# A change to a kernel

A Trainium2 kernel in raw Bass for eight cores. Each change is traced through the code before it is run; then its result is given, and at the end why.

## The inputs

From the reference program:

~~~python
kernel_name = 'mk_prb_d1_jaxref_1024_2ffdf8'
def setup_inputs(seed: int = 0):
    np.random.seed(seed)
    _w = jnp.asarray
    def _L0_attn_setup():
        import jax, jax.numpy as jnp
        import numpy as np
        D_MODEL = 1024
        D_STATE = 128
        D_CONV = 4
        EXPAND = 2
        HEADDIM = 64
        D_INNER = EXPAND * D_MODEL
        NHEADS = D_INNER // HEADDIM
        CONV_DIM = D_INNER + 2 * D_STATE
        D_IN_PROJ = 2 * D_INNER + 2 * D_STATE + NHEADS
        EPS = 1e-05
        B, L = (2, 4096)
        key = jax.random.key(seed)
        ks = jax.random.split(key, 8)
        return {'x': jax.random.normal(ks[0], (B, L, D_MODEL), dtype=jnp.float32), 'in_proj_w': jax.random.normal(ks[1], (D_MODEL, D_IN_PROJ), dtype=jnp.float32) * 0.02, 'conv_w': jax.random.normal(ks[2], (D_CONV, CONV_DIM), dtype=jnp.float32) * 0.2, 'conv_b': jnp.zeros((CONV_DIM,), dtype=jnp.float32), 'norm_w': jnp.ones((D_INNER,), dtype=jnp.float32), 'out_proj_w': jax.random.normal(ks[3], (D_INNER, D_MODEL), dtype=jnp.float32) * 0.02, 'dt_bias': jax.random.normal(ks[4], (NHEADS,), dtype=jnp.float32) * 0.1, 'A_log': jax.random.normal(ks[5], (NHEADS,), dtype=jnp.float32) * 0.1, 'D': jnp.ones((NHEADS,), dtype=jnp.float32)}
    _L0_attn_in = _L0_attn_setup()
    def _L0_ffn_setup():
        import jax, jax.numpy as jnp
        import numpy as np
        NUM_EXPERTS = 8
        TOP_K = 2
        N_EMBD = 1024
        B, T = (4, 2048)
        key = jax.random.key(seed)
        k_x, k_g, k_e = jax.random.split(key, 3)
        x = jax.random.normal(k_x, (B, T, N_EMBD), dtype=jnp.float32)
        scale = 1.0 / np.sqrt(N_EMBD)
        gate_w = jax.random.uniform(k_g, (NUM_EXPERTS, N_EMBD), dtype=jnp.float32, minval=-scale, maxval=scale)
        expert_w = jax.random.uniform(k_e, (NUM_EXPERTS, N_EMBD, N_EMBD), dtype=jnp.float32, minval=-scale, maxval=scale)
        return {'x': x, 'gate_w': gate_w, 'expert_w': expert_w}
    _L0_ffn_in = _L0_ffn_setup()
    _d = {
        "L0_attn_x": _L0_attn_in["x"],
        "L0_attn_in_proj_w": _L0_attn_in["in_proj_w"],
        "L0_attn_conv_w": _L0_attn_in["conv_w"],
        "L0_attn_conv_b": _L0_attn_in["conv_b"],
        "L0_attn_norm_w": _L0_attn_in["norm_w"],
        "L0_attn_out_proj_w": _L0_attn_in["out_proj_w"],
        "L0_attn_dt_bias": _L0_attn_in["dt_bias"],
        "L0_attn_A_log": _L0_attn_in["A_log"],
        "L0_attn_D": _L0_attn_in["D"],
        "L0_ffn_gate_w": _L0_ffn_in["gate_w"],
        "L0_ffn_expert_w": _L0_ffn_in["expert_w"],
    }
    _x0 = _d["L0_attn_x"]
    _d["L0_attn_x"] = jax.random.normal(jax.random.fold_in(jax.random.key(seed), 1), (8, 2048, 1024), dtype=_x0.dtype)
    del _x0
    return _d
~~~

## The kernel

This version passes the check below. Parts that the changes do not touch are left out, as marked.

~~~python
import numpy as np
import ml_dtypes
import concourse.bass as bass
import concourse.mybir as mybir
from concourse.bass_utils import run_bass_kernel_spmd
from contextlib import ExitStack
F32 = mybir.dt.float32
BF16 = mybir.dt.bfloat16
U32 = mybir.dt.uint32
I32 = mybir.dt.int32
BF = ml_dtypes.bfloat16
AF = mybir.ActivationFunctionType
ALU = mybir.AluOpType
AX = mybir.AxisListType
L = 2048
D = 1024
DI = 2048
NH = 32
HP = 64
NCH = 16
NK = 8
NE = 8
NSLOT = 39
# ... lines 24 to 27 left out
XT_AFTER = [25, 27, 29, 31]
NXU = 36
# ... lines 30 to 35 stand in the diff
C_DTB = 106
C_ALOG = 138
# ... lines 38 to 48 left out
C_END = 771
B_ID = 0
B_LTS = 128
B_ONE = 256
# ... lines 53 to 59 left out
class Ring:
# ... lines 61 to 63 left out
    def add(self, key):
        self.of[key] = self.n
        self.n += 1
def transpose_uses():
    r = Ring()
# ... lines 69 to 80 stand in the diff
        if s in G_AFTER:
            r.add(("g", G_AFTER.index(s)))
        if s in BT_AFTER:
            r.add(("bt", BT_AFTER.index(s)))
        if s in XT_AFTER:
            r.add(("xt", XT_AFTER.index(s)))
    return r
def build_nc():
# ... lines 89 to 93 left out
    di("x", [L, D], F32)
    di("wx", [18, 128, NK * 128], F32)
    di("wz", [4, 128, NK * 512], F32)
    di("wdg", [128, NK * 40], F32)
    di("wo", [16, 128, D], F32)
    di("we", [NE, 128, NK * D], F32)
    di("cf", [128, C_END], F32)
    di("cb", [128, B_END], BF16)
    out = nc.dram_tensor("out", [L, D], F32, kind="ExternalOutput").ap()
    xnd = nc.dram_tensor("xnd", [L, D], BF16, kind="Internal").ap()
    ysd = nc.dram_tensor("ysd", [NSLOT * 128, D], BF16, kind="Internal").ap()
    sxd = nc.dram_tensor("sxd", [DI, L], BF16, kind="Internal").ap()
    szd = nc.dram_tensor("szd", [NCH, 128, DI], BF16, kind="Internal").ap()
    tp = transpose_uses()
    with ExitStack() as top:
        E = top.enter_context
        def sem(name):
            return E(nc.semaphore(name))
        cf_ld = sem("cf_ld")
        id_ld = sem("id_ld")
        cb_ld = sem("cb_ld")
# ... lines 115 to 120 stand in the diff
        rstd = sem("rstd")
        nbias = sem("nbias")
# ... lines 123 to 133 left out
        sx_st = [sem("sx_st%d" % i) for i in range(4)]
        bt_tr = sem("bt_tr")
# ... lines 136 to 142 stand in the diff
        dt_sp = sem("dt_sp")
        dt_a = sem("dt_a")
        seg_mm = sem("seg_mm")
# ... lines 146 to 148 left out
        top_dlt = sem("top_dlt")
        top_exp = sem("top_exp")
# ... lines 151 to 165 left out
        e_mm = sem("e_mm")
# ... lines 167 to 169 left out
        wo_cast = sem("wo_cast")
        xf_ld = [sem("xf_ld%d" % i) for i in range(3)]
        x_tr = sem("x_tr")
# ... lines 173 to 196 left out
        def at(name, cols, dt, off):
            return nc.alloc_sbuf_tensor_at(name, [128, cols], dt, offset=off)
        o = base
        CF = at("CF", C_END, F32, o)
        o += C_END * 4 + 56
        o = (o + 63) // 64 * 64
        CB = at("CB", B_END, BF16, o)
# ... lines 204 to 244 left out
        BGO = o
# ... lines 246 to 248 left out
        ZST = [at("ZST%d" % i, 512, BF16, BGO + 6144 + i * 1024)
               for i in range(2)]
        o += L * 4
        XNO = o
        XN = at("XN", NK * L, BF16, XNO)
# ... lines 254 to 280 left out
        ANEG = at("ANEG", NH, F32, r + 1792)
# ... lines 282 to 287 left out
        DLT = at("DLT", NCH, F32, r + 1472)
# ... lines 289 to 304 left out
        HOTP = [at("HOTP%d" % i, D, BF16, room(3, 5 + i)) for i in range(2)]
        HOTV = [at("HOTV%d" % i, 8 * 200, BF16, room(1 + i, 5))
                for i in range(2)]
        p = o
# ... lines 309 to 314 stand in the diff
        p += 16384
        XB = [at("XB%d" % i, 1028, BF16, p + i * 2080) for i in range(2)]
# ... lines 317 to 322 left out
        ZST += [at("ZST%d" % i, 512, BF16, p + (i - 2) * 1024)
# ... lines 324 to 340 left out
        XF = rooms("XF", 3, 2 * DI, BF16, [WZO])
        SX = rooms("SX", 2, DI, BF16, SXO)
        SZ = rooms("SZ", 3, DI, BF16)
        DTX = rooms("DTX", 2, DI, BF16, [DTXO, XSTO])
        XD = rooms("XD", 2, DI, BF16)
        XC = rooms("XC", NXC, D, F32)
        U = rooms("U", NXC, D, BF16)
        S = rooms("S", 2, DI, BF16)
        YB, T1, T2, SQJ = [rooms(n, 1, DI, BF16)[0]
# ... lines 350 to 353 left out
        PA = E(nc.psum_tensor([128, 2048], F32))
        PT = E(nc.psum_tensor([128, 1024], F32))
        PZ = E(nc.psum_tensor([128, 1024], F32))
        PTB = PT[:].bitcast(BF16)
        ident = CB[:, B_ID:B_ID + 128]
        def v3(ap, a):
            return ap.rearrange("p (a b) -> p a b", a=a)
# ... lines 361 to 371 left out
        def read_out(key):
# ... lines 373 to 377 left out
            if kind == "rank":
# ... lines 379 to 394 left out
        def wt_of(ft):
            return ft % NWT, ft // NWT + 1
# ... lines 397 to 407 stand in the diff
                return BFM[:, half * D:(half + 1) * D]
            if ft == 1:
                return CFM[:, half * D:(half + 1) * D]
            return SXF[sx_no[n] % 4][:]
        def prog_sync(e):
# ... lines 413 to 421 left out
                            in_=SXF[m % 4][:]).then_inc(sx_st[m % 4], 16)
            def store_z(u):
# ... lines 424 to 430 stand in the diff
                for u in range(NZU - 4, NZU):
                    z_stored(e, u)
            def store_tokens(c):
                e.wait_ge(xn_act, c + 1)
                e.dma_start(out=xnd[c * 128:(c + 1) * 128, :], in_=XNT[c][:]
                            ).then_inc(xnd_st, 16)
# ... lines 437 to 439 left out
            for c in range(1, NCH):
                tokens(c)
# ... lines 442 to 452 stand in the diff
            for u in range(z_after(NXU - 1), NZU):
                store_z(u)
            def out_weights(kt):
                if kt == 0:
                    e.wait_ge(z_mm, NZU)
                if kt >= 2:
                    e.wait_ge(wo_cast, kt - 1)
                e.dma_start(out=WOS[kt % 2][:], in_=d["wo"][kt]
                            ).then_inc(wo_ld[kt % 2], 16)
            def slot_out(s):
                b = s % 2
# ... lines 464 to 484 stand in the diff
                if c == 0:
                    e.wait_ge(e_mm, NSLOT)
                if c >= 3:
                    e.wait_ge(gate, c - 2)
                e.dma_start(out=SZ[b][:], in_=szd[c]).then_inc(sz_ld[b], 16)
# ... lines 490 to 500 left out
            def last_out():
                c = NCH - 1
                b = c % NXC
                for j in range(2):
                    sl = slice(j * 512, j * 512 + 512)
                    e.wait_ge(fin, NCH + j)
                    e.dma_start(out=out[c * 128:(c + 1) * 128, sl],
                                in_=XC[b][:, sl]).then_inc(out_st[b], 16)
# ... lines 509 to 533 stand in the diff
            for b in range(NXC):
                extra = 1 if b == (NCH - 1) % NXC else 0
                e.wait_ge(out_st[b], 16 * ((NCH - 1 - b) // NXC + 1 + extra))
        def prog_gpsimd(e):
            def proj_weights(ft):
                b, nth = wt_of(ft)
                if ft >= NWT:
                    e.wait_ge(xh_mm, 2 * (ft - NWT) + 2)
                e.dma_start(out=WT[b][:], in_=d["wx"][ft]
                            ).then_inc(wt_ld[b], 16)
# ... lines 544 to 551 stand in the diff
                            ).then_inc(we_ld, 16)
            def expert(i):
                for k in range(NK):
                    expert_row(i, k)
            def rstd_of(c):
                e.wait_ge(ln_st, c + 1)
                e.tensor_scalar(RSTD[:, c:c + 1], MV[:, 2 * c + 1:2 * c + 2],
                                EPS, None, ALU.add).then_inc(rstd, 1)
# ... lines 560 to 580 left out
            e.memset(HALO[:], 0.0).then_inc(zero, 1)
            e.memset(MHALF[:], -0.5).then_inc(mhalf, 1)
# ... lines 583 to 595 stand in the diff
                    proj_weights(0)
                if c == 12:
# ... lines 598 to 605 stand in the diff
            e.wait_ge(xn_act, NCH)
            for n in range(NXU + 1):
                if n >= 1:
                    e.wait_ge(xh_mm, n)
                if n % 2 == 0 and NWT <= n // 2 + 3 < 18:
                    proj_weights(n // 2 + 3)
                if n == 3:
# ... lines 613 to 631 stand in the diff
                    slot_in(0)
                    slot_in(1)
            for s in range(2, NSLOT):
# ... lines 635 to 646 left out
            def add_second(c):
                b = c % NXC
                e.wait_ge(y1_ld[b], 16 * (c // NXC + 1))
                e.indirect_dma_start(
# ... lines 651 to 653 left out
                    compute_op=ALU.add).then_inc(y2_add[b], 16)
# ... lines 655 to 657 left out
            for c in range(NCH):
                e.wait_ge(ssq, c + 1)
                e.tensor_scalar(RMS[:, c:c + 1], SS[:, c:c + 1], EPS, None,
                                ALU.add).then_inc(ms_eps, 1)
# ... lines 662 to 668 left out
        def prog_tensor(e):
            def xn_transpose(c):
                e.wait_ge(xn_act, c + 1)
                if c == 0:
                    e.wait_ge(id_ld, 16)
                tp_wait(e, ("xn", c))
                dst = tpb(("xn", c), True)
                for k in range(NK):
                    li = e.transpose(dst[:, k * 128:(k + 1) * 128],
                                     XNT[c][:, k * 128:(k + 1) * 128], ident)
                li.then_inc(xn_tr, 1)
            def dt_gate(c):
                e.wait_ge(xn_ev, c + 1)
                if c == 0:
                    e.wait_ge(wdg_ld, 16)
                o_ = 1024 + c // 8 * 512 + c % 8 * 40
                dst = PA[:, o_:o_ + 40]
                for k in range(NK):
                    li = e.matmul(dst, XN[:, k * L + c * 128:
                                          k * L + (c + 1) * 128],
                                  WDG[:, k * 40:(k + 1) * 40],
                                  start=(k == 0), stop=(k == NK - 1))
                li.then_inc(dl_mm, 1)
            def x_proj(n):
# ... lines 693 to 698 stand in the diff
                    e.wait_ge(acc0, n - 1)
                for k in range(NK):
                    for j in range(2):
                        li = e.matmul(
                            PA[:, (n % 2) * 1024 + j * 512:
                               (n % 2) * 1024 + (j + 1) * 512],
                            WT[b][:, k * 128:(k + 1) * 128],
                            XN[:, k * L + half * D + j * 512:
                               k * L + half * D + (j + 1) * 512],
                            start=(k == 0), stop=(k == NK - 1))
# ... lines 709 to 725 stand in the diff
                e.matmul(tpb(("seg", 0)), CF[:, C_MSEG:C_MSEG + 128], DTA[:],
                         start=True, stop=True).then_inc(seg_mm, 1)
                tp_wait(e, ("seg", 1))
                dst = tpb(("seg", 1))
                e.matmul(dst[:, 0:480], CF[:, C_MAFT:C_MAFT + 128],
                         DTA[:, 0:480], start=True, stop=False)
                e.matmul(dst[:, 0:480], CF[:, C_MMID:C_MMID + 128],
                         DTA[:, 32:512], start=False, stop=True
                         ).then_inc(seg_mm, 1)
            def ranks():
                e.wait_ge(cb_ld, 16)
                e.wait_ge(sel, 1)
                tp_wait(e, ("rank", 0))
                dst = tpb(("rank", 0))
                e.matmul(dst[:, 0:128], CB[:, B_LTS:B_LTS + 128], MSUM[:],
                         start=True, stop=False)
                for c in range(NCH - 1):
                    m = NCH - 1 - c
                    e.matmul(v3(dst[:, (c + 1) * 8:128], m),
                             CB[:, B_ONE:B_ONE + 128],
                             mid(MSUM[:, c * 8:(c + 1) * 8], m, 8),
                             start=False, stop=(c == NCH - 2))
                for c in range(NCH):
                    li = e.matmul(dst[:, 128:136], CB[:, B_ONE:B_ONE + 128],
                                  MSUM[:, c * 8:(c + 1) * 8],
                                  start=(c == 0), stop=(c == NCH - 1))
                li.then_inc(rank_mm, 1)
            def slot_ids(g):
                if g == 0:
                    tp_wait(e, ("ids", 0))
                dst = tpb(("ids", 0))[:, 0:200]
                e.wait_ge(hot, g + 1)
                for i in range(8):
                    li = e.matmul(dst, HOTP[g % 2][:, i * 128:(i + 1) * 128],
                                  HOTV[g % 2][:, i * 200:(i + 1) * 200],
# ... lines 761 to 788 stand in the diff
                for j in range(4):
                    c = 4 * q4 + j
                    li = e.matmul(dst[:, j * 128:(j + 1) * 128],
# ... lines 792 to 794 left out
                li.then_inc(g_mm, 1)
            def b_transpose(i):
                tp_wait(e, ("bt", i))
                dst = tpb(("bt", i), True)
                for j in range(8):
                    c = 8 * i + j
                    li = e.transpose(dst[:, j * 128:(j + 1) * 128],
                                     BFM[:, c * 128:(c + 1) * 128], ident)
# ... lines 803 to 809 stand in the diff
                else:
                    if c == 2:
                        e.wait_ge(st_ev, NSLOT)
# ... lines 813 to 816 left out
                for j in range(8):
                    o_ = (h * 8 + j) * 256 + c % 2 * 128
                    li = e.transpose(dst[:, j * 128:(j + 1) * 128],
                                     XF[b][:, o_:o_ + 128], ident)
                li.then_inc(x_tr, 1)
            def slot_transpose(s):
# ... lines 823 to 825 left out
                for k in range(NK):
                    li = e.transpose(dst[:, k * 128:(k + 1) * 128],
                                     XST[s % 3][:, k * 128:(k + 1) * 128],
                                     ident)
                li.then_inc(st_tr, 1)
            def slot_expert(s):
                if s == 0:
                    e.wait_ge(we_ld, 16 * NK * NE)
# ... lines 834 to 843 left out
                for k in range(NK):
                    for j in range(2):
                        li = e.matmul(
# ... lines 847 to 857 left out
                li.then_inc(e_mm, 1)
# ... lines 859 to 873 left out
            def p_half(c, h):
                e.wait_ge(dtx, c + 1)
                if c == 0 and h == 0:
                    e.wait_ge(e_ev, NSLOT)
# ... lines 878 to 880 left out
                for j in range(2):
                    if c > 0:
                        o_ = h * 1024 + j * 512
# ... lines 884 to 886 left out
                for j in range(2):
                    o_ = h * 1024 + j * 512
                    li = e.matmul(PA[:, j * 512:(j + 1) * 512],
# ... lines 890 to 892 left out
                li.then_inc(p_mm, 1)
            def y_half(c, h):
# ... lines 895 to 897 left out
                if c == 0 and h == 0:
                    e.wait_ge(dtx, 1)
                    e.wait_ge(e_ev, NSLOT - 1)
# ... lines 901 to 903 left out
                for j in range(2):
                    if c > 0:
                        o_ = h * 1024 + j * 512
# ... lines 907 to 910 left out
                for j in range(2):
                    o_ = h * 1024 + j * 512
                    li = e.matmul(PA[:, 1024 + j * 512:1536 + j * 512],
# ... lines 914 to 916 left out
                li.then_inc(y_mm, 1)
            def y_transpose(c):
# ... lines 919 to 922 left out
                for k in range(16):
                    li = e.transpose(PTB[:, k * 128:(k + 1) * 128],
                                     GG[c % 2][:, k * 128:(k + 1) * 128],
                                     ident)
                    if k % 8 == 7:
                        li.then_inc(yt_tr, 1)
            def out_proj(c):
                if c == 0:
                    e.wait_ge(z_ev, NZU)
                    e.wait_ge(wo_cast, 16)
# ... lines 933 to 938 left out
                for k, j in order:
# ... lines 940 to 944 left out
                    li = e.matmul(PZ[:, j * 512:(j + 1) * 512],
# ... lines 946 to 949 left out
                    if c == NCH - 1 and k == 15:
                        li.then_inc(o_mm, 1)
                if c < NCH - 1:
                    li.then_inc(o_mm, 1)
# ... lines 954 to 971 left out
        def prog_scalar(e):
# ... lines 973 to 978 left out
            def x_out(n):
                ft, half = unit(n)
                b = n % 2
                ps = PA[:, b * 1024:(b + 1) * 1024]
# ... lines 983 to 995 left out
                e.activation(ACC[b][:], ps, AF.Identity,
                             scale=CF[:, C_CW + ft * 4:C_CW + ft * 4 + 1],
                             bias=CF[:, C_CB + ft:C_CB + ft + 1]
                             ).then_inc(acc0, 1)
            def x_silu(n):
# ... lines 1001 to 1003 left out
                    e.wait_ge(sx_st[m % 4], 16 * (m // 4))
                e.activation(silu_out(n), ACC[n % 2][:], AF.Silu
# ... lines 1006 to 1016 stand in the diff
                src = v3(PA[:, 1024 + h * 512:1344 + h * 512], 8)
# ... lines 1018 to 1021 left out
            e.wait_ge(zero, 1)
# ... lines 1023 to 1032 stand in the diff
            for n in range(NXU + 1):
                if n < NXU:
# ... lines 1035 to 1056 stand in the diff
                                 ).then_inc(seg_exp, 1)
                    e.wait_ge(seg_mm, 2)
                    e.activation(WST[:, 0:480], tpb(("seg", 1))[:, 0:480],
                                 AF.Exp).then_inc(wst_ev, 1)
            def out_weight(kt):
                e.wait_ge(wo_ld[kt % 2], 16 * (kt // 2 + 1))
                e.activation(WOUT[:, kt * D:(kt + 1) * D], WOS[kt % 2][:],
                             AF.Identity, scale=CF[:, C_NW + kt:C_NW + kt + 1]
                             ).then_inc(wo_cast, 1)
            def slot_t_out(s):
# ... lines 1067 to 1069 left out
                else:
                    e.wait_ge(e_mm, s - 1)
                e.copy(XTT[s % 2][:], tpb(("slot", s), True)
                       ).then_inc(st_ev, 1)
            def sx_out(c, h):
                e.wait_ge(x_tr, 2 * c + h + 1)
# ... lines 1076 to 1084 left out
            for u in range(z_after(NXU - 1), NZU):
                z_out(u)
            for s in range(NSLOT):
                if s + 1 < NSLOT:
                    slot_t_out(s + 1)
                if s + 1 in XT_AFTER:
                    i = XT_AFTER.index(s + 1)
# ... lines 1092 to 1094 left out
            def y_out(c, h):
# ... lines 1096 to 1098 left out
                e.copy(YB[:, h * 1024:(h + 1) * 1024],
                       PA[:, 1024:2048]).then_inc(yb_ev, 1)
# ... lines 1101 to 1125 left out
        def prog_vector(e):
# ... lines 1127 to 1133 left out
            def x_conv(n):
# ... lines 1135 to 1138 left out
                for t in range(1, 4):
                    if t > 1:
                        e.drain()
                    li = e.scalar_tensor_tensor(
                        ACC[b][:], XB[b][:, 4 - t:1028 - t],
                        CF[:, C_CW + ft * 4 + t:C_CW + ft * 4 + t + 1],
                        ACC[b][:], ALU.mult, ALU.add)
                li.then_inc(conv, 1)
            def xn_out(c):
                e.wait_ge(xn_tr, c + 1)
                e.tensor_copy(v3(XN[:], NK)[:, :, c * 128:(c + 1) * 128],
                              v3(tpb(("xn", c), True), NK)
                              ).then_inc(xn_ev, 1)
            def first_of(m, mask):
# ... lines 1153 to 1156 left out
                e.tensor_tensor(v3(PRI[:], NCH), v3(EQ[:], NCH),
                                mid(CF[:, C_IOTR:C_IOTR + 8], NCH, 8),
# ... lines 1159 to 1162 left out
                e.tensor_tensor(v3(mask, NCH), v3(PRI[:], NCH),
                                inner(MXP[:], NCH, 8), ALU.is_equal)
# ... lines 1165 to 1172 stand in the diff
                e.scalar_tensor_tensor(DTE[:], DTR[:], -1.0, DTR[:],
                                       ALU.mult, ALU.max).then_inc(dt_abs, 1)
            def top_two():
# ... lines 1176 to 1179 left out
                e.scalar_tensor_tensor(LG2[:], M1[:], -3e38, LOG[:],
                                       ALU.mult, ALU.add)
# ... lines 1182 to 1185 left out
                e.tensor_tensor(DLT[:], TOP2[:], TOP1[:], ALU.subtract
                                ).then_inc(top_dlt, 1)
                first_of(LG2[:], M2[:])
# ... lines 1189 to 1194 stand in the diff
                e.drain()
                e.tensor_tensor(v3(DTA[:], NCH), v3(DTF[:], NCH),
                                mid(ANEG[:], NCH, NH), ALU.mult
                                ).then_inc(dt_a, 1)
                e.wait_ge(top_exp, 1)
                e.tensor_scalar(TOP1[:], DLT[:], 1.0, None, ALU.add)
# ... lines 1201 to 1203 left out
                e.tensor_tensor(W12[:, 16:32], DLT[:], W12[:, 0:16], ALU.mult)
# ... lines 1205 to 1216 left out
            def positions():
                e.wait_ge(rank_mm, 1)
                ps = tpb(("rank", 0))
                e.tensor_copy(NCNT[:], ps[:, 128:136])
                e.drain()
                e.tensor_tensor(v3(CMP[:, 0:128], 8), inner(NCNT[:], 8, 16),
                                mid(CF[:, C_J128:C_J128 + 16], 8, 16),
                                ALU.is_gt)
                e.drain()
                e.reduce_sum(SLT[:], v3(CMP[:, 0:128], 8), axis=AX.X)
                e.drain()
                e.tensor_tensor(v3(CMP[:, 0:64], 8), mid(SLT[:], 8, 8),
                                v3(CF[:, C_LT8:C_LT8 + 64], 8), ALU.mult)
                e.drain()
                e.reduce_sum(SBAS[:], v3(CMP[:, 0:64], 8), axis=AX.X)
                e.drain()
                e.tensor_tensor(SINC[:], SBAS[:], SLT[:], ALU.add)
                e.tensor_scalar(SBAS[:], SBAS[:], 128.0, None, ALU.mult)
                e.drain()
                e.tensor_tensor(v3(POS[:], NCH), v3(ps[:, 0:128], NCH),
                                mid(SBAS[:], NCH, 8), ALU.add
                                ).then_inc(rank_ev, 1)
                e.drain()
                e.tensor_tensor(M1[:], M1[:], POS[:], ALU.mult)
                e.tensor_tensor(M2[:], M2[:], POS[:], ALU.mult)
                e.drain()
                e.reduce_sum(POSF[:, 0:16], v3(M1[:], NCH), axis=AX.X)
                e.reduce_sum(POSF[:, 16:32], v3(M2[:], NCH), axis=AX.X)
                e.drain()
                e.tensor_copy(PU1[:], POSF[:, 0:16])
                e.tensor_copy(PU2[:], POSF[:, 16:32])
                e.tensor_tensor(v3(CMP[:], 40), mid(SINC[:], 40, 8),
                                inner(CF[:, C_IOTS:C_IOTS + 40], 40, 8),
                                ALU.is_le)
                e.drain()
                e.reduce_sum(ESF[:, 0:40], v3(CMP[:], 40)[:, :, 0:7],
                             axis=AX.X)
                e.drain()
                e.tensor_scalar(ESI[:, 0:40], ESF[:, 0:40], float(D),
                                None, ALU.mult).then_inc(route, 1)
            def one_hot(g):
                i8 = slice(g * 8, (g + 1) * 8)
                e.drain()
                e.tensor_tensor(v3(CMP[:], 8), inner(POSF[:, i8], 8, 40),
                                mid(CF[:, C_J128S:C_J128S + 40], 8, 40),
                                ALU.is_ge)
                e.drain()
                e.reduce_sum(SLOT[:, i8], v3(CMP[:], 8), axis=AX.X)
                e.drain()
                e.scalar_tensor_tensor(OFFS[:, i8], SLOT[:, i8], -128.0,
                                       POSF[:, i8], ALU.mult, ALU.add)
                e.tensor_tensor(v3(HIT[:], 8), inner(SLOT[:, i8], 8, 40),
                                mid(CF[:, C_IOTS:C_IOTS + 40], 8, 40),
                                ALU.is_equal)
                if g >= 2:
                    e.wait_ge(ids_mm, g - 1)
                e.drain()
                e.tensor_tensor(v3(HOTP[g % 2][:], 8),
                                inner(OFFS[:, i8], 8, 128),
                                mid(CB[:, B_IOT:B_IOT + 128], 8, 128),
                                ALU.is_equal)
                hv = v3(HOTV[g % 2][:], 8)
                e.tensor_scalar(hv[:, :, 0:40], v3(HIT[:], 8),
                                CF[:, C_IOTP:C_IOTP + 1], None, ALU.mult)
                c0 = C_CHK + (g % 2) * 8
                e.tensor_tensor(hv[:, :, 40:80], v3(HIT[:], 8),
                                inner(CF[:, c0:c0 + 8], 8, 40), ALU.mult)
                for i, part in enumerate((WHI, WMID, WLO)):
                    li = e.tensor_tensor(
                        hv[:, :, 80 + i * 40:120 + i * 40], v3(HIT[:], 8),
                        inner(part[:, i8], 8, 40), ALU.mult)
                li.then_inc(hot, 1)
            def ids_out():
# ... lines 1290 to 1294 left out
                e.scalar_tensor_tensor(IDF[:], ps[:, 40:80], 128.0, IDF[:],
                                       ALU.mult, ALU.add)
                e.tensor_tensor(WSL[:], WSL[:], ps[:, 120:160], ALU.add)
                e.drain()
                e.tensor_copy(IDX[:], IDF[:]).then_inc(ids_ev, 1)
                e.tensor_tensor(WSL[:], WSL[:], ps[:, 160:200], ALU.add
                                ).then_inc(ids_ev, 1)
# ... lines 1302 to 1328 stand in the diff
                if q4 == 0:
                    for i in range(4):
                        e.wait_ge(sx_st[i], 16 * 8)
                    for u in range(NZU - 4, NZU):
                        z_stored(e, u)
# ... lines 1334 to 1341 left out
            def slot_out(s):
                e.wait_ge(e_mm, s + 1)
                if s >= 2:
                    e.wait_ge(ys_st[s % 2], 16 * (s // 2))
                e.tensor_scalar(YST[s % 2][:],
                                PA[:, (s % 2) * 1024:(s % 2 + 1) * 1024],
                                WSL[:, s:s + 1], None, ALU.mult
                                ).then_inc(e_ev, 1)
            def decay_x(c):
                e.wait_ge(sx_ev, 2 * c + 2)
                if c == 1:
                    e.wait_ge(st_tr, NSLOT)
                if c >= 2:
                    e.wait_ge(y_mm, 2 * (c - 1))
                e.tensor_tensor(v3(DTX[c % 2][:], HP), v3(SX[c % 2][:], HP),
                                mid(DTER[:, c * NH:(c + 1) * NH], HP, NH),
                                ALU.mult).then_inc(dtx, 1)
            def skip_x(c):
                if c == 0:
                    e.wait_ge(e_mm, NSLOT)
                e.tensor_tensor(v3(XD[c % 2][:], HP), v3(SX[c % 2][:], HP),
                                mid(DVB[:], HP, NH), ALU.mult
                                ).then_inc(xd, 1)
            def state_new(c, h):
                e.wait_ge(p_mm, 2 * c + h + 1)
                sl = slice(h * 1024, (h + 1) * 1024)
# ... lines 1368 to 1371 left out
            def decay_y(c, h):
                e.wait_ge(yb_ev, 2 * c + h + 1)
                sl = slice(h * 1024, (h + 1) * 1024)
# ... lines 1375 to 1403 left out
            def last_residual():
# ... lines 1405 to 1408 left out
                for j in range(2):
                    sl = slice(j * 512, j * 512 + 512)
# ... lines 1411 to 1458 left out
def _consts(conv_w, conv_b, norm_w, dt_bias, a_log, dvec):
    pm = _perm()
# ... lines 1461 to 1467 left out
    cf[:, C_ALOG:C_ALOG + NH] = a_log[None]
    cf[:, C_DV:C_DV + NH] = dvec[None]
# ... lines 1470 to 1472 left out
    cf[:, C_LT8:C_LT8 + 64] = (b < a).reshape(-1)
# ... lines 1474 to 1490 left out
def make_inputs(L0_attn_x, L0_attn_in_proj_w, L0_attn_conv_w, L0_attn_conv_b,
# ... lines 1492 to 1496 left out
    pm = _perm()
    wi = f32(L0_attn_in_proj_w)
    def tiles(w, n, f):
        return np.ascontiguousarray(
            w.reshape(NK, 128, n, f).transpose(2, 1, 0, 3)
            .reshape(n, 128, NK * f))
    wxbc = np.concatenate([wi[:, 2 * DI:2 * DI + 256], wi[:, DI:2 * DI][:, pm]],
# ... lines 1504 to 1514 stand in the diff
                                .reshape(16, 128, D)),
        we=np.ascontiguousarray(we.reshape(NE, NK, 128, D).transpose(0, 2, 1, 3)
                                .reshape(NE, 128, NK * D)),
# ... lines 1518 to 1525 left out
~~~

## The check

Each version is built for the chip and then run in the instruction-level simulator with its race detector on. The run must end, and the outputs must be finite and agree with the reference within bounds. A version can fail by a data race, a semaphore race, a deadlock, NaN or inf, wrong values, a read of memory that it has not written, or a refusal by the build. The simulator fills memory that was never written with NaN and refuses most reads of bytes that still belong to an earlier tile.

## Change 1, to the kernel above

~~~diff
--- before.py
+++ after.py
@@ -30,6 +30,10 @@
 NZU = 64
 NZL = 6
 NWT = 4
+N_RANK = 9
+N_SEG = 13
+HOT_AT = [15, 17, 20, 22]
+IDS_AT = [18, 20, 23, 25]
 C_CW = 0
 C_CB = 72
 C_NW = 90
@@ -69,12 +73,12 @@
     for c in range(NCH):
         r.add(("xn", c))
     for n in range(NXU):
-        if n == 11:
+        if n == N_RANK:
+            r.add(("rank", 0))
+        if n == N_SEG:
             r.add(("seg", 0))
             r.add(("seg", 1))
-        if n == 12:
-            r.add(("rank", 0))
-        if n == 15:
+        if n == IDS_AT[0]:
             r.add(("ids", 0))
     for s in range(NSLOT):
         r.add(("slot", s))
@@ -115,6 +119,7 @@
         wdg_ld = sem("wdg_ld")
         wt_ld = [sem("wt_ld%d" % i) for i in range(NWT)]
         wz_ld = [sem("wz_ld%d" % i) for i in range(2)]
+        wq_ld = [sem("wq_ld%d" % i) for i in range(4)]
         we_ld = sem("we_ld")
         x_ld = [sem("x_ld%d" % i) for i in range(NCH)]
         ln_st = sem("ln_st")
@@ -136,7 +141,7 @@
         bt_ev = sem("bt_ev")
         z_mm = sem("z_mm")
         z_ev = sem("z_ev")
-        z0_st = [sem("z0_st%d" % i) for i in range(4)]
+        z0_st = [sem("z0_st%d" % i) for i in range(8)]
         z_st = [sem("z_st%d" % i) for i in range(4)]
         a_neg = sem("a_neg")
         dt_abs = sem("dt_abs")
@@ -309,6 +314,7 @@
         XSTO = p
         XST = [at("XST%d" % i, D, BF16, p + i * 2048) for i in range(3)]
         SXF.append(at("SXF3", D, BF16, p + 4096))
+        ZSTX = [at("ZSTX%d" % i, 512, BF16, p + i * 1024) for i in range(4)]
         p += 3 * 2048
         WZO = p
         WZ = [at("WZ%d" % i, NK * 512, BF16, p + i * 8192) for i in range(2)]
@@ -397,11 +403,19 @@
         def xf_of(p):
             b = 0 if p < 2 else (p - 1) % 3
             return b, (p + 1 if p < 2 else (p - 2) // 3 + (3 if b == 0 else 1))
+        def z_buf(u):
+            if u < NCH:
+                return (ZST + ZSTX)[u % 8]
+            return ZST[u % 4]
         def z_stored(e, u):
             if u < NCH:
-                e.wait_ge(z0_st[u % 4], 16 * (u // 4 + 1))
+                e.wait_ge(z0_st[u % 8], 16 * (u // 8 + 1))
             else:
                 e.wait_ge(z_st[u % 4], 16 * ((u - NCH) // 4 + 1))
+        def z_bank(u):
+            if u == 2 or u == 3:
+                return PA[:, (u - 2) * 512:(u - 1) * 512]
+            return PZ[:, u % 2 * 512:(u % 2 + 1) * 512]
         def silu_out(n):
             ft, half = unit(n)
             if ft == 0:
@@ -424,7 +438,7 @@
                 blk, c = u // 16, u % 16
                 e.wait_ge(z_ev, u + 1)
                 e.dma_start(out=szd[c, :, blk * 512:(blk + 1) * 512],
-                            in_=ZST[u % 4][:]).then_inc(z_st[u % 4], 16)
+                            in_=z_buf(u)[:]).then_inc(z_st[u % 4], 16)
             def all_stored():
                 for i in range(4):
                     e.wait_ge(sx_st[i], 16 * 8)
@@ -442,11 +456,11 @@
             e.dma_start(out=CF[:], in_=d["cf"]).then_inc(cf_ld, 16)
             e.dma_start(out=CB[:, 128:], in_=d["cb"][:, 128:]
                         ).then_inc(cb_ld, 16)
-            for c in range(NCH):
-                store_tokens(c)
             for n in range(NXU + 1):
                 if n >= 1 and n - 1 in sx_no:
                     store_x(n - 1)
+                if n < NCH:
+                    store_tokens(n)
                 if n < NXU:
                     for u in range(z_after(n - 1), z_after(n)):
                         store_z(u)
@@ -464,21 +478,22 @@
                 e.wait_ge(e_ev, s + 1)
                 e.dma_start(out=ysd[s * 128:(s + 1) * 128, :], in_=YST[b][:]
                             ).then_inc(ys_st[b], 16)
-            def pair_x(p):
+            def pair_x(p, j):
                 b, nth = xf_of(p)
-                if p == 0:
-                    all_stored()
-                    e.wait_ge(wo_cast, 16)
-                if p == 2:
-                    e.wait_ge(e_mm, NSLOT)
-                if p == 1:
-                    e.wait_ge(x_tr, 4)
-                if p >= 4:
-                    e.wait_ge(x_tr, 4 * p - 8)
+                if j == 0:
+                    if p == 0:
+                        all_stored()
+                        e.wait_ge(wo_cast, 16)
+                    if p == 2:
+                        e.wait_ge(e_mm, NSLOT)
+                    if p == 1:
+                        e.wait_ge(x_tr, 4)
+                    if p >= 4:
+                        e.wait_ge(x_tr, 4 * p - 8)
                 e.dma_start(
-                    out=v3(XF[b][:], 16),
+                    out=v3(XF[b][:], 16)[:, 4 * j:4 * j + 4, :],
                     in_=sxd.rearrange("(a q) t -> q a t", q=128)[
-                        :, :, p * 256:(p + 1) * 256]
+                        :, 4 * j:4 * j + 4, p * 256:(p + 1) * 256]
                 ).then_inc(xf_ld[b], 16)
             def chunk_z(c):
                 b = c % 3
@@ -509,25 +524,30 @@
             for s in range(NSLOT):
                 if s < 16:
                     out_weights(s)
-                if s == 20:
-                    pair_x(0)
-                if s == 33:
-                    pair_x(1)
+                if 19 <= s < 23:
+                    pair_x(0, s - 19)
+                if 32 <= s < 36:
+                    pair_x(1, s - 32)
                 slot_out(s)
             chunk_z(0)
-            pair_x(2)
+            for j in range(4):
+                pair_x(2, j)
             chunk_z(1)
             chunk_res(0)
             chunk_z(2)
             chunk_res(1)
-            pair_x(3)
+            for j in range(4):
+                pair_x(3, j)
             for c in range(NCH):
                 if c + 3 < NCH:
                     chunk_z(c + 3)
-                if c % 2 == 0 and 4 <= c // 2 + 3 < NCH // 2:
-                    pair_x(c // 2 + 3)
+                j = c % 2 * 2
+                if 4 <= c // 2 + 3 < NCH // 2:
+                    pair_x(c // 2 + 3, j)
                 if c >= 1:
                     chunk_out(c - 1)
+                if 4 <= c // 2 + 3 < NCH // 2:
+                    pair_x(c // 2 + 3, j + 1)
                 if c + 2 < NCH:
                     chunk_res(c + 2)
             last_out()
@@ -544,8 +564,13 @@
             def z_weights(blk):
                 if blk >= 2:
                     e.wait_ge(z_mm, 16 * (blk - 1))
-                e.dma_start(out=WZ[blk % 2][:], in_=d["wz"][blk]
+                e.dma_start(out=WZ[blk % 2][:], in_=d["wz"][blk],
+                            max_dma_last_dim=4096
                             ).then_inc(wz_ld[blk % 2], 16)
+            def z_quarter(q):
+                sl = slice(q * 1024, (q + 1) * 1024)
+                e.dma_start(out=WZ[0][:, sl], in_=d["wz"][0][:, sl]
+                            ).then_inc(wq_ld[q], 16)
             def expert_row(i, k):
                 e.dma_start(out=WE[k][:, i * D:(i + 1) * D],
                             in_=d["we"][i][:, k * D:(k + 1) * D]
@@ -583,13 +608,14 @@
             e.wait_ge(mhalf, 1)
             def store_z(u):
                 e.wait_ge(z_ev, u + 1)
-                e.dma_start(out=szd[u, :, 0:512], in_=ZST[u % 4][:]
-                            ).then_inc(z0_st[u % 4], 16)
+                e.dma_start(out=szd[u, :, 0:512], in_=z_buf(u)[:]
+                            ).then_inc(z0_st[u % 8], 16)
             e.dma_start(out=WDG[:], in_=d["wdg"]).then_inc(wdg_ld, 16)
-            z_weights(0)
+            for q in range(4):
+                z_quarter(q)
             for c in range(NCH):
-                if c >= 5:
-                    store_z(c - 5)
+                if c >= 7:
+                    store_z(c - 7)
                 rstd_of(c)
                 shift_of(c)
                 if c == 8:
@@ -598,8 +624,8 @@
                     z_weights(1)
                 if c == 14:
                     proj_weights(1)
-            for u in range(NCH - 5, NCH):
-                if u == NCH - 3:
+            for u in range(NCH - 7, NCH):
+                if u == NCH - 5:
                     proj_weights(2)
                     proj_weights(3)
                 store_z(u)
@@ -613,19 +639,23 @@
                     z_weights(2)
                 if n == 15:
                     z_weights(3)
-                if n == 16:
+                if n == 17:
                     e.wait_ge(xn_tr, NCH)
                     e.wait_ge(xnd_st, 16 * NCH)
-                if n == 22:
+                if n == 27:
                     e.wait_ge(dec, 1)
                     e.wait_ge(ids_ev, 2)
-                if n < 28:
-                    i = (0, 1, 2, 3, 7, 6, 5)[n // 4]
-                    expert_row(i, n % 4 * 2)
-                    expert_row(i, n % 4 * 2 + 1)
-                if n == 28 or n == 29:
-                    expert_row(4, 2 * n - 52)
-                    expert_row(4, 2 * n - 51)
+                if n < 25 and n != 16:
+                    m = n - (n > 16)
+                    i = (0, 1, 2, 3, 7, 6)[m // 4]
+                    expert_row(i, m % 4 * 2)
+                    expert_row(i, m % 4 * 2 + 1)
+                if 27 <= n < 31:
+                    expert_row(5, 2 * n - 54)
+                    expert_row(5, 2 * n - 53)
+                if n == 31 or n == 33:
+                    expert_row(4, n - 27)
+                    expert_row(4, n - 26)
                 if n >= 30 and n % 2 == 0:
                     expert_row(4, (n // 2 - 1) % NWT)
                 if n == 33:
@@ -693,6 +723,8 @@
                 ft, half = unit(n)
                 b, nth = wt_of(ft)
                 e.wait_ge(wt_ld[b], 16 * nth)
+                if n == 0:
+                    e.wait_ge(z_ev, 4)
                 if n == 1:
                     e.wait_ge(dl_ev, 2)
                 if n >= 2:
@@ -709,17 +741,34 @@
                 li.then_inc(xh_mm, 1)
             def z_proj(u):
                 blk, c = u // 16, u % 16
-                e.wait_ge(wz_ld[blk % 2], 16 * (blk // 2 + 1))
-                if u >= 2:
+                if blk >= 1:
+                    e.wait_ge(wz_ld[blk % 2], 16 * ((blk + 1) // 2))
+                if u >= 6:
                     e.wait_ge(z_ev, u - 1)
-                b = u % 2
+                elif u >= 4:
+                    e.wait_ge(z_ev, u - 3)
                 for k in range(NK):
+                    if blk == 0:
+                        rhs = WZ[0][:].rearrange("p (q k f) -> p k q f",
+                                                 q=4, k=NK)[:, k]
+                    else:
+                        rhs = WZ[blk % 2][:, k * 512:(k + 1) * 512]
                     li = e.matmul(
-                        PZ[:, b * 512:(b + 1) * 512],
+                        z_bank(u),
                         XN[:, k * L + c * 128:k * L + (c + 1) * 128],
-                        WZ[blk % 2][:, k * 512:(k + 1) * 512],
+                        rhs, start=(k == 0), stop=(k == NK - 1))
+                li.then_inc(z_mm, 1)
+            def z_part(c, q):
+                e.wait_ge(wq_ld[q], 16)
+                for k in range(NK):
+                    o_ = q * 1024 + k * 128
+                    li = e.matmul(
+                        z_bank(c)[:, q * 128:(q + 1) * 128],
+                        XN[:, k * L + c * 128:k * L + (c + 1) * 128],
+                        WZ[0][:, o_:o_ + 128],
                         start=(k == 0), stop=(k == NK - 1))
-                li.then_inc(z_mm, 1)
+                if q == 3:
+                    li.then_inc(z_mm, 1)
             def segments():
                 e.wait_ge(dt_a, 1)
                 tp_wait(e, ("seg", 0))
@@ -761,28 +810,45 @@
                                   start=(g == 0 and i == 0),
                                   stop=(g == 3 and i == 7))
                 li.then_inc(ids_mm, 1)
-            for c in range(4):
-                xn_transpose(c)
-                if c >= 1:
-                    dt_gate(c - 1)
-            for c in range(NCH):
-                if c >= 3:
-                    dt_gate(c)
+            xn_transpose(0)
+            xn_transpose(1)
+            dt_gate(0)
+            z_part(0, 0)
+            z_part(0, 1)
+            xn_transpose(2)
+            dt_gate(1)
+            z_part(1, 0)
+            z_part(1, 1)
+            z_part(0, 2)
+            xn_transpose(3)
+            dt_gate(2)
+            z_part(2, 0)
+            z_part(2, 1)
+            z_part(1, 2)
+            z_part(2, 2)
+            z_part(0, 3)
+            z_part(1, 3)
+            xn_transpose(4)
+            dt_gate(3)
+            z_part(2, 3)
+            for q in range(4):
+                z_part(3, q)
+            xn_transpose(5)
+            for c in range(4, NCH):
+                dt_gate(c)
                 z_proj(c)
-                if c == 2:
-                    xn_transpose(4)
-                if 3 <= c < NCH - 2:
+                if c < NCH - 2:
                     xn_transpose(c + 2)
             for n in range(NXU):
                 x_proj(n)
                 for u in range(z_after(n - 1), z_after(n)):
                     z_proj(u)
-                if n == 11:
+                if n == N_RANK:
+                    ranks()
+                if n == N_SEG:
                     segments()
-                if n == 12:
-                    ranks()
-                if 15 <= n < 19:
-                    slot_ids(n - 15)
+                if n in IDS_AT:
+                    slot_ids(IDS_AT.index(n))
             def products(q4):
                 tp_wait(e, ("g", q4))
                 dst = tpb(("g", q4))
@@ -803,7 +869,7 @@
                 li.then_inc(bt_tr, 1)
             def x_transpose(c, h):
                 b, nth = xf_of(c // 2)
-                e.wait_ge(xf_ld[b], 16 * nth)
+                e.wait_ge(xf_ld[b], 64 * nth)
                 if c < 2:
                     tp_wait(e, ("xt", 2 * c + h))
                     dst = tpb(("xt", 2 * c + h), True)
@@ -1006,11 +1072,13 @@
                              ).then_inc(silu, 1)
             def z_out(u):
                 e.wait_ge(z_mm, u + 1)
-                if u >= 4:
+                if 16 <= u < 20:
+                    z_stored(e, u - 8)
+                elif u >= 20:
                     z_stored(e, u - 4)
-                e.activation(ZST[u % 4][:],
-                             PZ[:, u % 2 * 512:(u % 2 + 1) * 512],
-                             AF.Silu
+                elif u >= 8:
+                    z_stored(e, u - 8)
+                e.activation(z_buf(u)[:], z_bank(u), AF.Silu
                              ).then_inc(z_ev, 1)
             def dt_out(h):
                 e.wait_ge(dl_mm, 8 * (h + 1))
@@ -1023,10 +1091,10 @@
             e.activation(WST[:, 0:1], HALO[:, 0:1], AF.Identity)
             for c in range(NCH):
                 normalise(c)
-                if c >= 3:
-                    z_out(c - 3)
+                if c >= 4:
+                    z_out(c - 4)
             dt_out(0)
-            for u in range(NCH - 3, NCH):
+            for u in range(NCH - 4, NCH):
                 z_out(u)
             dt_out(1)
             e.wait_ge(cf_ld, 16)
@@ -1035,22 +1103,21 @@
                     x_out(n)
                 if n >= 1:
                     x_silu(n - 1)
-                if n == 7:
-                    e.activation(ANEG[:], CF[:, C_ALOG:C_ALOG + NH], AF.Exp
-                                 ).then_inc(a_neg, 1)
                 if n < NXU:
                     for u in range(z_after(n - 1), z_after(n)):
                         z_out(u)
                 if n == 8:
+                    e.activation(ANEG[:], CF[:, C_ALOG:C_ALOG + NH], AF.Exp
+                                 ).then_inc(a_neg, 1)
                     e.wait_ge(dt_abs, 1)
                     e.activation(DTE[:], DTE[:], AF.Exp, scale=-1.0
                                  ).then_inc(dt_sp, 1)
+                    e.wait_ge(top_dlt, 1)
+                    e.activation(DLT[:], DLT[:], AF.Exp).then_inc(top_exp, 1)
                     e.wait_ge(dt_sp, 1)
                     e.activation(DTE[:], DTE[:], AF.Ln, bias=1.0
                                  ).then_inc(dt_sp, 1)
-                    e.wait_ge(top_dlt, 1)
-                    e.activation(DLT[:], DLT[:], AF.Exp).then_inc(top_exp, 1)
-                if n == 11:
+                if n == N_SEG:
                     e.wait_ge(seg_mm, 1)
                     e.activation(EC[:], tpb(("seg", 0)), AF.Exp)
                     e.activation(E2[:], tpb(("seg", 0)), AF.Exp, scale=-1.0
@@ -1165,8 +1232,6 @@
                 e.drain()
             def dt_first():
                 e.wait_ge(dl_ev, 2)
-                e.wait_ge(a_neg, 1)
-                e.tensor_scalar_mul(ANEG[:], ANEG[:], -1.0)
                 e.tensor_tensor(v3(DTR[:], NCH), v3(DTR[:], NCH),
                                 mid(CF[:, C_DTB:C_DTB + NH], NCH, NH), ALU.add)
                 e.drain()
@@ -1189,6 +1254,8 @@
                 e.tensor_tensor(MSUM[:], M1[:], M2[:], ALU.add
                                 ).then_inc(sel, 1)
             def dt_second():
+                e.wait_ge(a_neg, 1)
+                e.tensor_scalar_mul(ANEG[:], ANEG[:], -1.0)
                 e.wait_ge(dt_sp, 2)
                 e.scalar_tensor_tensor(DTF[:], DTR[:], 0.0, DTE[:],
                                        ALU.max, ALU.add)
@@ -1302,27 +1369,31 @@
             for c in range(NCH + 2):
                 if c < NCH:
                     stats(c)
-                if c >= 2:
+                if c == 1:
+                    xn_out(0)
+                if c >= 3:
                     xn_out(c - 2)
             e.wait_ge(cf_ld, 16)
             e.tensor_copy(DVB[:], CF[:, C_DV:C_DV + NH])
             for n in range(NXU):
                 x_conv(n)
-                if n == 7:
+                if n == 4:
                     dt_first()
+                if n == 6:
                     top_two()
-                if n == 8:
+                if n == 9:
                     dt_second()
                 if n == 11:
+                    positions()
+                if n == N_SEG + 1:
                     dt_third()
-                if n == 12:
-                    positions()
-                if n == 13:
                     e.wait_ge(cb_ld, 16)
+                    e.wait_ge(seg_mm, 2)
+                if n == HOT_AT[1]:
                     e.wait_ge(xnd_st, 16 * NCH)
-                if 13 <= n < 17:
-                    one_hot(n - 13)
-                if n == 18:
+                if n in HOT_AT:
+                    one_hot(HOT_AT.index(n))
+                if n == IDS_AT[3] + 1:
                     ids_out()
             def products_out(q4):
                 e.wait_ge(g_mm, q4 + 1)
@@ -1504,11 +1575,14 @@
                           axis=1)
     wdg = np.concatenate([wi[:, 2 * DI + 256:], f32(L0_ffn_gate_w).T], axis=1)
     we = f32(L0_ffn_expert_w).transpose(0, 2, 1)
+    wz = tiles(wi[:, :DI][:, pm], 4, 512)
+    wz[0] = (wz[0].reshape(128, NK, 4, 128).transpose(0, 2, 1, 3)
+             .reshape(128, NK * 512))
     cf, cb = _consts(f32(L0_attn_conv_w), f32(L0_attn_conv_b),
                      f32(L0_attn_norm_w), f32(L0_attn_dt_bias),
                      f32(L0_attn_A_log), f32(L0_attn_D))
     shared = dict(
-        wx=tiles(wxbc, 18, 128), wz=tiles(wi[:, :DI][:, pm], 4, 512),
+        wx=tiles(wxbc, 18, 128), wz=wz,
         wdg=np.ascontiguousarray(wdg.reshape(NK, 128, 40).transpose(1, 0, 2)
                                  .reshape(128, NK * 40)),
         wo=np.ascontiguousarray(f32(L0_attn_out_proj_w)[pm]
~~~

### Trace

1. Inventory in diff order.
- Constants: `N_RANK = 9`, `N_SEG = 13`, `HOT_AT`, `IDS_AT`. The ring order becomes rank, seg0, seg1, ids.
- Semaphores: `wq_ld` (4) is new, and `z0_st` grows from 4 to 8.
- SBUF: `ZSTX`, four 1024-byte buffers from `p`, lies on `XST[0]` and `XST[1]`. `z_buf`, `z_stored` and `z_bank` are new or altered. Units 2 and 3 use PA columns 0 to 1023.
- Sync: `store_tokens` is interleaved. `pair_x` is split in four on `xf_ld`.
- Gpsimd: block 0 weights arrive as quarters, `store_z` runs 7 behind, and expert rows are rescheduled with the `ids_ev` wait moved from n=22 to n=27.
- Tensor: `z_part`, changed waits in `z_proj` and `x_proj(0)`, new places for `ranks`, `segments` and `slot_ids`. The `xf_ld` target becomes 64.
- Scalar: `z_out` waits, 4 behind, and a new place for `ANEG`.
- Vector: `xn_out(0)` at c=1, and the routing steps respaced.
- Host: `wz[0]` is reordered.

2. Block 0 weights. The host puts block 0 in order (q, k, f). `z_part` reads `o_ = q * 1024 + k * 128`, and `z_proj` reads `"p (q k f) -> p k q f"` at k, giving 4x128 columns in order. Both match. `z_weights(0)` is gone, so `wz_ld[0]` first rises for blk 2, whose target is 16*(3//2)=16. For blk 1 it is 16 and for blk 3 it is 32. These counts agree.

3. PSUM groups in `z_part`. Could `start` on quarter 2 damage quarters 0 and 1 in the same bank? The Trainium skill's PSUM page states that `first_mm` clears bits and not data. Each quarter finishes its 8 matmuls before another starts, so the sums stay.

4. Bank reuse. u=4 overwrites PZ bank 0 after `z_ev` 1, u=5 bank 1 after 2, and u=6 after 5. PA banks 0 and 1 hold units 2 and 3, and `x_proj(0)` waits `z_ev` 4. `dt_gate` uses columns from 1024. No overlap remains.

5. Start-up cycle. PE reaches `z_proj(6)` and waits `z_ev` 5, that is `z_out(4)` after `normalise(8)`. That needs `stats(8)`, which follows `xn_out(5)`, whose transpose was issued before the loop. Gpsimd at c=8 needs only `store_z(1)`. Vector calls `xn_out` for 0, then 1 to 15. Transposes 0 to 5, then 6 to 15, cover all sixteen. There is no cycle.

6. Z staging buffers. u=8 waits store 0, and u=15 waits store 7 (`z0_st[7]` at 16). u=16 to 19 wait stores 8 to 11, which last used `ZST[0..3]`. Who waits for stores 12 to 15 (`z0_st[4..7]` at 32)? `all_stored` and `products_out` ask only for `z_stored(60..63)`. In the old code u=16 to 19 called `z_stored(u - 4)`, which was exactly 12 to 15. That wait is gone from every printed line. Afterwards `slot_in(0)` at n=33 fills `XST[0]`, on which `ZSTX[0]` lies, and `chunk_z(12)` on sync reads `szd[12]`, whose first 512 columns come from that store. The body of `slot_in` is left out, so a wait there cannot be excluded. For the DRAM read, the printed waits of `chunk_z` are `e_mm`, `gate` and nothing on `z0_st`. The skill's DMA page says completion is not FIFO and only the full semaphore shows that data landed.

7. Expert rows against routing scratch. `HOTP[i]` is at `room(3, 5 + i)`, 2048 bytes. `HOTV[i]` is at `room(1 + i, 5)`, with 1600 bf16 = 3200 bytes. Which bytes are these? The definition of `room` is left out. If the first index is the row k of `WE` and the second the expert, `HOTP[1]` is expert 6 in `WE[3]`, and `HOTV[0]` and `HOTV[1]` run from expert 5 into expert 6 of `WE[1]` and `WE[2]`. The other reading would put `HOTP[0]` on expert 3 of `WE[5]`, which the old loop loaded at n=14 while `one_hot` ran at 13 to 16. The load order 0,1,2,3,7,6,5 also fits the first reading.

8. Old timing on that reading. Expert 6 started at n=20, after `xh_mm` 20. `slot_ids(3)` was issued after `x_proj(18)` and before `x_proj(19)`, and matmuls complete in order, so its reads were over.

9. New timing. For n>16, m=n-1. Expert 6 has m=20 to 23, so n=21 to 24. At n=21 rows 0 and 1 load, at n=22 rows 2 and 3, behind `xh_mm` 21 and 22 only. `one_hot(2)` runs on vector after `x_conv(20)` and writes `HOTV[0]`, and `slot_ids(2)` reads it after `x_proj(23)`. `expert_row(6, 1)` at n=21 writes those `WE[1]` bytes with no wait on `hot` or `ids_mm`. Likewise `one_hot(3)` at 22 writes `HOTP[1]` and `HOTV[1]`, read after `x_proj(25)`, while `expert_row(6, 3)` and `expert_row(6, 2)` at n=22 write the same bytes. The `ids_ev` wait comes only at n=27, after all of expert 6. Nothing orders the pairs.

10. Routing order otherwise. `top_two` at vector n=6 precedes `ranks` at PE n=9. `positions` at 11 frees the rank bank before `segments` at 13. `dt_second` at 9 needs `a_neg` and `dt_sp` 2, produced by scalar at n=8, which waits for `dt_abs` (n=4) and `top_dlt` (n=6). `one_hot(2)` at 20 needs `ids_mm` 1 from PE 18. `ids_out` at 26 needs PE 25, and gpsimd at 27 has already issued weights through ft 16. All progress.

11. Expert coverage. n=0 to 24 except 16 gives 24 trips, six experts. Expert 5 loads at 27 to 30. Expert 4 rows 4 to 7 load at 31 and 33, and the remaining rows at n=30, 32, 34, 36 give indices 2, 3, 0, 1. All 64 rows are loaded.

12. `pair_x`. Four DMAs add 64 and the target is `64 * nth`. The `j == 0` guard precedes the others on the same queue's sequencer. In the loop, c even issues 0 and 1, and c odd issues 2 and 3. Counts agree.

13. Weighing. Step 9 is met first: expert 6 loads are unordered with writes and reads of the one-hot scratch. It rests on the index meaning inferred in step 7. Step 6 is a second, independent unordered access: the last four block 0 stores against the later `szd` read. Both are races over memory, and no deadlock or build refusal was found. The forecast is a data race.

Verdict before the run: it fails with a data race (chance of passing: 5 in 100).

### Result

The version failed with a data race.

~~~text
RaceCondition: Single-core race (core 0)
WRITE(HOTV0_154) without proper synchronization with prior op WRITE(WE1_75) that updates we_ld to 672, but this WRITE only waited on we_ld >= 448. The prior op is SDMA packets on SWDGE queue 0 (qPoolDynamic) engines 0,1,2,3,4,5,6,7,8,9,10,11,12,13,14,15 (#79 on engine 0).
Prior Instruction I-8550 :  PL DMACopy out=[dt.bfloat16@WE1_75_set+6144:[[8192, 128], [1, 1024]]] in=[dt.float32@we_set+6292480:[[8192, 128], [1, 1024]]] queue=qPoolDynamic mode=Copy oob_is_err=True cce_op=AluOpType.bypass single_packet=False ant_dge_precooked=False  update:S[we_ld]+=16
Current Instruction I-6561 : DVE TensorScalarPtr out=[dt.bfloat16@HOTV0_154_set:[[1600, 128], [200, 8], [1, 40]]] in=[dt.bfloat16@HIT_151_set:[[320, 128], [1, 320]], dt.float32@CF_43_set+370:[[771, 128], [1, 1]]] op0=AluOpType.mult reverse0=False op1=AluOpType.bypass reverse1=False apply_transpose=False is_tensor_scalar_addr=False is_scalar_tensor_tensor=False is_tensor_tensor_scan=False negate_second_output=False 
~~~

## Trying a fix

Step 9 found this. The load that brings `we_ld` to 672 = 16 * 42 is row 42, `expert_row(6, 1)` at n=21; `WE1_75_set+6144` is expert 6, so step 7's reading holds. The vector write to HOTV0 is ordered only after 448 = 16 * 28 rows.

~~~diff
--- before.py
+++ after.py
@@ -646,10 +646,12 @@
                     e.wait_ge(dec, 1)
                     e.wait_ge(ids_ev, 2)
-                if n < 25 and n != 16:
+                if n < 21 and n != 16:
                     m = n - (n > 16)
-                    i = (0, 1, 2, 3, 7, 6)[m // 4]
+                    i = (0, 1, 2, 3, 7)[m // 4]
                     expert_row(i, m % 4 * 2)
                     expert_row(i, m % 4 * 2 + 1)
                 if 27 <= n < 31:
+                    expert_row(6, 2 * n - 54)
+                    expert_row(6, 2 * n - 53)
                     expert_row(5, 2 * n - 54)
                     expert_row(5, 2 * n - 53)
@@ -660,4 +662,6 @@
                     expert_row(4, (n // 2 - 1) % NWT)
                 if n == 33:
+                    for u in range(NCH - 4, NCH):
+                        z_stored(e, u)
                     slot_in(0)
                     slot_in(1)
~~~

Expert 6 now loads at n=27 to 30, behind `ids_ev` 2, so every one-hot write and matmul read is over. The rows still number 40 + 16 + 8 = 64. The new waits at n=33 also put stores 12 to 15 before `slot_in(0)` and, through `e_mm`, before `chunk_z`, which settles step 6. The stores were issued long before, so no cycle arises. The remaining risks are four rows per trip on one queue and a hidden fault in lines left out. Chance of passing: 82 in 100.

The patched version passed the check.

The run confirms that expert 6 behind `ids_ev` cures the reported race; the patched version was not run on a chip. "so step 7's reading holds" is shown only for `HOTV[0]` on `WE[1]`; the rest infers left-out `room`. Delaying all eight rows gives up their earlier loading. Moving the n=27 guard to n=21 is another place, not run. The `z0_st` waits were not tested alone and add order already present.

## Why change 1 failed

A wait for full completion of the weight load before the one-hot write is not enough here: that write would then overwrite the weights. The load must follow the last read of the scratch bytes that it overwrites. In change 1, `expert_row(6, 1)` at n=21 waits only for `xh_mm` 21, while `slot_ids(2)` reads `HOTV[0]` after `x_proj(23)`. Before the change, expert 6 began at n=20, behind `slot_ids(3)`, which PE issued before `x_proj(19)`. A chip can be harmed: weights or one-hot values can be overwritten (not run).

The trace in hindsight. The forecast was right, and step 9 decided it. Step 7 inferred the meaning of `room` from left-out lines; the message bears it out for `HOTV[0]` on `WE[1]`, not for the other scratch buffers.

Step 13 is wrong where it calls step 6 "a second, independent unordered access" and says "Both are races over memory". In step 6, stores 12 to 15 have no `z0_st` wait, but they are issued on the gpsimd queue before every expert row. The Trainium skill's DMA page states that each of the 16 engines raises the semaphore only after its earlier writes have landed. PE waits for all of `we_ld` before slot 0, and sync waits `e_mm` before `chunk_z(0)`, so `szd[12]` is written before it is read. The bytes of `ZSTX` are covered likewise: gpsimd at n=33 has waited `xh_mm` 33, and `x_proj(32)` waits for ft 16, issued after those stores.

The trace also passes over one moved wait. The kernel before the change waited `xnd_st` before `one_hot(0)`, and change 1 waits it only before `one_hot(1)`. The patched version keeps that later place and passed, so it is no failure of this check.

The counts in steps 2, 4, 5, 8, 9, 11 and 12 recompute as written.

To carry over. When weight loads are rescheduled into memory that still serves as routing scratch, compare each row's new issue point with the last scratch read. Check also that every row that overlaps the scratch is issued behind some wait that is itself ordered after that read, including rows where a buffer spills past its first slot. It need not be the wait on `ids_ev`: before the change, `xh_mm` 20 gave this order.
